# A change to a kernel

A Trainium2 kernel in raw Bass. Each change is traced through the code before it is run; then its result is given, and at the end why.

## The inputs

From the reference program:

~~~python
kernel_name = 'mk_adj_resnorm_d2_adj_r2_7d6f2f'
~~~

The reference program's inputs, by name, type and shape:

~~~text
x: float32 [2048, 512]
adj: float32 [2048, 2048]
L0_gnn_W_seq: float32 [512, 512]
L0_gnn_a1: float32 [32]
L0_gnn_a2: float32 [32]
L0_gnn_W_out: float32 [512, 512]
L0_gnn_b_out: float32 [512]
L1_gnn_W: float32 [8, 512, 64]
L1_gnn_a1: float32 [8, 64]
L1_gnn_a2: float32 [8, 64]
L1_gnn_W1: float32 [256, 512]
L1_gnn_b1: float32 [256]
L1_gnn_W2: float32 [128, 256]
L1_gnn_b2: float32 [128]
L1_gnn_W3: float32 [256, 128]
L1_gnn_b3: float32 [256]
L1_gnn_W4: float32 [512, 256]
L1_gnn_b4: float32 [512]
~~~

## The kernel

This version passes the check below. Parts that the changes do not touch are left out, as marked.

~~~python
from contextlib import ExitStack
import concourse.bass as bass
from concourse import mybir
ds = bass.ds
P = 128
N = 2048
D = 512
T = N // P
KT = D // P
PARTS = 3
UNITS = 16
MASK_SLOTS = 8
STEP_SLOTS = 4
AHEAD = 5
THR_AT, HIGH_AT, MIDDLE_AT, BUILD_AT = 9, 10, 14, (4, 11, 15)
BANKS = 8
BIG = 2.0 ** 80
TIE = 60.0
MINUS8 = 0xB8B8B8B8
LIFT = 64.0
EPS = 1e-5
class Layer:
    def __init__(self, name, heads, body_units, vector_tiles, whole_tiles):
        self.name = name
        self.H = heads
        self.DH = D // heads
        self.C = self.DH + 1
        self.W = heads * N // UNITS
        self.NI = self.W // P
        self.per_bank = self.NI // BANKS
        self.UH = UNITS // heads
        self.PT = T // self.UH
        self.TILE = 2 * PARTS * self.C
        self.SB = body_units
        self.Q = UNITS // body_units
        self.vector_tiles = vector_tiles
        self.whole_tiles = whole_tiles
        self.scalar_tiles = [t for t in range(T) if t not in vector_tiles]
    def head(self, q, s):
        return self.SB // self.UH * q + s // self.UH
    def pack_slot(self, s):
        return s // self.UH % 2
    def half(self, s):
        return s % self.UH
L0 = Layer("l0", 16, 2, (5, 11), tuple(range(0, T, 2)))
L1 = Layer("l1", 8, 4, (), ())
LAYERS = (L0, L1)
def gat_kernel(nc, xT, x, adjT, w_seq, a1_0, a2_0, w_out, b_out, w_heads, a1_1, a2_1,
               w1T, b1, w2T, b2, w3T, b3, w4T, b4, out, rows, x1_keep):
    dt = mybir.dt
    ALU = mybir.AluOpType
    ACT = mybir.ActivationFunctionType
    X = mybir.AxisListType.X
    f32, bf16, f8, u32 = dt.float32, dt.bfloat16, dt.float8e4, dt.uint32
    RMAX = bass.bass_isa.ReduceOp.max
    ctx = ExitStack()
    with ctx:
        def sb(name, shape, dtype):
            return ctx.enter_context(nc.sbuf_tensor(name, shape, dtype))
        def sem(name):
            return ctx.enter_context(nc.semaphore(name))
        near8 = sb("near8", [P, T, N], f8)
# ... lines 63 to 65 left out
        w_proj = sb("w_proj", [P, 2, KT, D], f32)
# ... lines 67 to 75 left out
        b3_sb = sb("b3_sb", [P, 2], f32)
        ident = sb("ident", [P, P], f32)
        wa = sb("wa", [P, 2, KT, 32], f32)
        ab = sb("ab", [P, T * 32], f32)
        tmp = sb("tmp", [P, T * 16], f32)
        tmp2 = sb("tmp2", [P, T * 16], f32)
        bmax_part = sb("bmax_part", [P, 16], f32)
        bmax = sb("bmax", [P, 16], f32)
        BB = sb("BB", [P, T * 16 * 2], f32)
        ww = sb("ww", [P, T * 16 * 2], f32)
        thr = sb("thr", [P, T * 16 * 2], f32)
        thr_unit = sb("thr_unit", [P, 2, 2, T], f32)
        prod = sb("prod", [P, 1056], f32)
        steps = sb("steps", [P, STEP_SLOTS, N], f8)
        step_v = sb("step_v", [P, N], f8)
        num = sb("num", [P, 1056], f32)
        den = sb("den", [P, 528], f32)
# ... lines 93 to 97 left out
        RING0, ROW0 = 0, MASK_SLOTS * 2 * L0.W
# ... lines 99 to 101 left out
        ARENA = PACK0 + 2 * 2 * T * L0.TILE
        ROW_AT = {"l0": ROW0, "l1": ROW1}
        PACK_AT = {"l0": PACK0, "l1": PACK1}
        arena = sb("arena", [P, ARENA // 4], f32)
        flat = arena[:, :]
        adj_in = flat[:, 0:2 * N].rearrange("p (s n) -> p s n", s=2)
        wprod = flat[:, 2 * N:3 * N]
        a_bc = flat[:, 3 * N:4 * N].rearrange("p (v n) -> p v n", v=4)
        resid = flat[:, 0:T * D].rearrange("p (t d) -> p t d", t=T)
        scT = flat[0:32, 13312:13312 + N]
        TMP = T * D
# ... lines 113 to 119 left out
        psum = ctx.enter_context(nc.psum_tensor("psum", [P, BANKS, 512], f32))
        x_in = [sem(f"x_in_{c}") for c in range(4)]
        w_in = [sem(f"w_in_{i}") for i in range(3)]
        a_in = sem("a_in")
        const_in = sem("const_in")
        net_in = sem("net_in")
        adj_in_done = [sem(f"adj_in_done_{i}") for i in range(2)]
        adj_made = sem("adj_made")
        ident_step = sem("ident_step")
        dve_order = sem("dve_order")
        pe_gate = sem("pe_gate")
        act_gate = sem("act_gate")
        dve_gate = sem("dve_gate")
        S = {}
        for lay in LAYERS:
# ... lines 135 to 152 left out
        x1_turned = sem("x1_turned")
        x1_copied = sem("x1_copied")
        x1_out = sem("x1_out")
# ... lines 156 to 170 left out
        def bb(lay):
            return BB[:, 0:T * lay.H * 2].rearrange("p (t h m) -> p t h m", t=T, m=2)
        def wv(lay):
            return ww[:, 0:T * lay.H * 2].rearrange("p (h t m) -> p h t m", t=T, m=2)
        def thrv(lay):
            return thr[:, 0:T * lay.H * 2].rearrange("p (h m t) -> p h m t", t=T, m=2)
        def abv(lay):
            return ab[:, 0:T * 2 * lay.H].rearrange("p (t c) -> p t c", t=T)
        def prodv(lay):
            return prod[:, 0:lay.PT * 2 * lay.C].rearrange("p (t m c) -> p t m c", t=lay.PT, m=2)
        def masks(lay, slot, m):
            o = (slot * 2 + m) * lay.W
            return flat.bitcast(f8)[:, o:o + lay.W]
        def row(lay, slot):
            o = ROW_AT[lay.name] // 4 + slot * lay.W
            return flat[:, o:o + lay.W]
        def pack(lay, slot):
            o = PACK_AT[lay.name] // 2 + slot * T * lay.TILE
            return flat.bitcast(bf16)[:, o:o + T * lay.TILE].rearrange(
                "p (t m r c) -> p t m r c", t=T, m=2, r=PARTS)
        def bank_out(lay, it, m0, m1):
            c = PARTS * lay.C
            o = (it % lay.per_bank) * 2 * c
            return psum[:, it // lay.per_bank, o + m0 * c:o + m1 * c]
        def near(lay, s, t):
            return near8[:, t, lay.half(s) * lay.W:(lay.half(s) + 1) * lay.W]
        def v_bank(lay, t):
            return 4 + t % 3 if lay is L0 else 6
        BLOCK = 3
        FREED = T - BLOCK
        block = ctx.enter_context(nc.Block())
        @block.sync
        def _(sp):
            def store_rows(lay):
                sp.wait_ge(S[lay.name, "scores_copied"], 4)
                sp.dma_start(rows[0:lay.H, :], scT[0:lay.H, :]).then_inc(S[lay.name, "a_rows_out"], 16)
            def load_rows(lay):
                units = rows[0:lay.H, :].rearrange("h (g n) -> (h g) n", g=lay.UH)
                def unit(q, s):
                    sp.dma_start(row(lay, s), units[ds(2 * q + s, 1), :].partition_broadcast(P))\
                        .then_inc(S[lay.name, f"row_loaded{s}"], 16)
                sp.wait_ge(S[lay.name, "a_rows_out"], 16)
                for s in range(2):
                    unit(0, s)
                with sp.Fori(1, UNITS // 2, 1) as q:
                    for s in range(2):
                        sp.wait_ge(S[lay.name, "masks_made"], 32 * q + (T * s - T + T + STEP_SLOTS))
                        unit(q, s)
            sp.dma_start(w_proj[:, 0, :, :], w_seq.rearrange("(k p) n -> p k n", p=P)).then_inc(w_in[0], 16)
            for v, src in enumerate((a1_0, a2_0)):
                sp.dma_start(a_bc[:, v, 0:L0.DH], src.partition_broadcast(P)).then_inc(a_in, 16)
            for c in range(4):
                sp.dma_start(featT[:, 4 * c:4 * c + 4, :, :].rearrange("p t k n -> p (t k n)"),
                             xT[:, c, :]).then_inc(x_in[c], 16)
            for v, src in enumerate((a1_1, a2_1)):
                sp.dma_start(a_bc[:, 2 + v, :], src.partition_broadcast(P)).then_inc(a_in, 16)
            sp.dma_start(w_proj[:, 1, :, :], w_heads.rearrange("(k p) n -> p k n", p=P)).then_inc(w_in[1], 16)
            for t in range(T):
                if t >= 2:
                    sp.wait_ge(adj_made, t - 1)
                sp.dma_start(adj_in[:, t % 2, :], adjT[t * P:(t + 1) * P, :])\
                    .then_inc(adj_in_done[t % 2], 16)
                if t == 2:
                    store_rows(L0)
            for dst, src in ((b_out_sb[:, :], b_out.partition_broadcast(P)),
                             (b1_sb[:, :], b1), (b2_sb[:, :], b2), (b3_sb[:, :], b3)):
                sp.dma_start(dst, src).then_inc(const_in, 16)
            sp.wait_ge(S["l0", "v_ready"], T)
            sp.dma_start(w_proj[:, 0, :, :], w_out.rearrange("(k p) n -> p k n", p=P)).then_inc(w_in[2], 16)
            load_rows(L0)
            sp.wait_ge(S["l0", "acc_ready"], BANKS * UNITS)
            for t in range(T):
                if t >= 2:
                    sp.wait_ge(resid_in[t % 2], 16 * (t // 2))
                sp.dma_start(resid[:, t, :], x[t * P:(t + 1) * P, :]).then_inc(resid_in[t % 2], 16)
            with sp.Fori(0, T // 2, 1) as q:
                for s in range(2):
                    sp.wait_ge(x1_made, 2 * q + (s + 1))
                    sp.dma_start(x1_keep[ds(2 * q + s, 1), :, :].rearrange("o p d -> p (o d)"),
                                 resid[:, ds(2 * q + s, 1), :].rearrange("p o d -> p (o d)"))\
                        .then_inc(x1_out, 16)
            store_rows(L1)
            sp.wait_ge(S["l1", "v_ready"], T)
            for dst, src in ((w1_sb, w1T.rearrange("(k p) n -> p k n", p=P)),
                             (w2_sb, w2T.rearrange("(k p) n -> p k n", p=P)),
                             (w3_sb, w3T),
                             (w4_sb, w4T.rearrange("(k p) n -> p k n", p=P)),
                             (b4_sb, b4.partition_broadcast(P))):
                sp.dma_start(dst, src).then_inc(net_in, 16)
            sp.wait_ge(x1_out, 16 * T)
            sp.wait_ge(x1_turned, T)
            load_rows(L1)
            sp.wait_ge(S["l1", "acc_ready"], BANKS * UNITS)
            for t in range(T):
                if t >= 2:
# ... lines 266 to 286 left out
        def _(act):
            def exps(lay):
                n = lay.name
                act.wait_ge(S[n, "exps_ready"], 2)
                nc.scalar.activation(BB[:, 0:T * lay.H * 2], BB[:, 0:T * lay.H * 2], ACT.Exp)\
                    .then_inc(S[n, "exps_made"], 1)
                nc.scalar.activation(ww[:, 0:T * lay.H * 2], ww[:, 0:T * lay.H * 2], ACT.Exp)\
                    .then_inc(S[n, "exps_made"], 1)
            def copy_v(lay, t):
                act.wait_ge(S[lay.name, "v_ready"], t + 1)
                nc.scalar.activation(vals[:, t, :], psum[:, v_bank(lay, t), :], ACT.Copy)\
                    .then_inc(S[lay.name, "v_copied"], 1)
            def part_of(lay, slot, g):
                return pack(lay, slot)[:, g * lay.PT:(g + 1) * lay.PT]
            def high(lay, slot, g, n_made):
                act.wait_ge(S[lay.name, "x_made"], n_made)
                nc.scalar.activation(part_of(lay, slot, g)[:, :, :, 0, :], prodv(lay), ACT.Copy)\
                    .then_inc(S[lay.name, "hi_made"], 1)
            def middle(lay, slot, g, n_made):
                act.wait_ge(S[lay.name, "r_made"], n_made)
                nc.scalar.activation(part_of(lay, slot, g)[:, :, :, 1, :], prodv(lay), ACT.Copy)\
                    .then_inc(S[lay.name, "mid_made"], 1)
            def compares(lay):
                n = lay.name
                mine = lay.scalar_tiles
                for g in range(lay.UH):
                    high(lay, 0, g, g + 1)
                    middle(lay, 0, g, g + 1)
                def unit(q, s, build):
                    act.wait_ge(S[n, f"row_loaded{s % 2}"], 16 * (lay.SB // 2) * q + 16 * (s // 2 + 1))
                    act.wait_ge(S[n, "thr_made"], lay.SB * q + (s + 1))
                    for c, t in enumerate(mine):
                        before = mine[c - STEP_SLOTS]
                        back = 0 if c >= STEP_SLOTS else T
                        act.wait_ge(S[n, "masks_made"],
                                    T * lay.SB * q + (T * s - back + before + 1 + T + STEP_SLOTS))
                        act.sem_inc(act_gate, 1)
                        nc.scalar.activation(steps[:, (c + s * len(mine)) % STEP_SLOTS, 0:lay.W],
                                             row(lay, s % 2), ACT.Sigmoid,
                                             bias=thr_unit[:, s % 2, 0, t:t + 1], scale=BIG, saturate=False)\
                            .then_inc(S[n, "step_made"], 1)
                        nxt = s + lay.UH
                        if build and t == HIGH_AT:
                            if lay.half(s) == 0 and not (isinstance(q, int) and q == 0 and s == 0):
                                act.wait_ge(S[n, "acc_ready"], BANKS * lay.SB * q + BANKS * s)
                            high(lay, lay.pack_slot(nxt), lay.half(s), lay.SB * q + (s + 1 + lay.UH))
                        if build and t == MIDDLE_AT:
                            middle(lay, lay.pack_slot(nxt), lay.half(s), lay.SB * q + (s + 1 + lay.UH))
                for s in range(lay.SB):
                    unit(0, s, True)
                with act.Fori(1, lay.Q - 1, 1) as q:
                    for s in range(lay.SB):
                        unit(q, s, True)
                for s in range(lay.SB):
                    unit(lay.Q - 1, s, s < lay.SB - lay.UH)
            for t in range(4):
                copy_v(L0, t)
            exps(L0)
            for t in range(4, T):
                copy_v(L0, t)
            act.wait_ge(S["l0", "a_rows_out"], 16)
            compares(L0)
            for t in range(-1, T + 7):
                if 0 <= t + 1 < T:
                    act.wait_ge(h_turned, t + 2)
                    nc.scalar.activation(hT[:, (t + 1) % 2, :, :],
# ... lines 353 to 362 left out
                if 0 <= t - 6 < T:
                    act.wait_ge(x1_turned, t - 5)
                    nc.scalar.activation(feat[:, t - 6, :], psum[:, 4 + (t - 6) % 2, :], ACT.Copy)\
                        .then_inc(x1_copied, 1)
                if 0 <= t - 7 < T:
                    copy_v(L1, t - 7)
            exps(L1)
            act.wait_ge(S["l1", "a_rows_out"], 16)
            act.wait_ge(x1_out, 16 * T)
            compares(L1)
            def enc_exp(t):
                act.wait_ge(min_made, t + 1)
                nc.scalar.activation(eb[:, t % 2, :], eb[:, t % 2, :], ACT.Exp).then_inc(exp_made, 1)
            def enc_copy(t):
                act.wait_ge(e_turned, t + 1)
                nc.scalar.activation(encT[:, t // 4 % 2, :, t % 4 * P:(t % 4 + 1) * P],
                                     psum[:, t % 2, :].rearrange("p (k n) -> p k n", k=KT),
                                     ACT.Copy).then_inc(e_copied, 1)
            def relu(c, i, dst, bank, bias):
                act.wait_ge(h_ready, 5 * c + i + 1)
                nc.scalar.activation(dst, psum[:, bank, :], ACT.Relu, bias=bias).then_inc(h_made, 1)
# ... lines 384 to 414 left out
        def _(dve):
            ordered = [0]
            def link(ins):
                ordered[0] += 1
                ins.then_inc(dve_order, 1)
                dve.wait_ge(dve_order, ordered[0])
            def scores_of_weights(lay, i):
                dve.wait_ge(w_in[i], 16)
                dve.wait_ge(a_in, 64)
                length = lay.DH if lay is L0 else D
                groups = KT * D // length
                for v in range(2):
                    link(nc.vector.tensor_tensor(
                        wprod.rearrange("p (g l) -> p g l", l=length),
                        w_proj[:, i, :, :].rearrange("p k n -> p (k n)").rearrange("p (g l) -> p g l", l=length),
                        a_bc[:, 2 * i + v, 0:length].unsqueeze(1).broadcast_to([P, groups, length]), ALU.mult))
                    last = nc.vector.tensor_reduce(
                        wa[:, i, :, v * lay.H:(v + 1) * lay.H],
                        wprod.rearrange("p (k h d) -> p k h d", k=KT, d=lay.DH), X, ALU.add)
                    if v == 0:
                        link(last)
                    else:
                        last.then_inc(S[lay.name, "wa_made"], 1)
            def copy_scores(lay, c):
                n = lay.name
                dve.wait_ge(S[n, "scores_ready"], c + 1)
                nc.vector.tensor_copy(scT[0:2 * lay.H, c * 512:(c + 1) * 512], psum[0:2 * lay.H, 7, :])\
                    .then_inc(S[n, "scores_copied"], 1)
            def factors(lay):
                n, H = lay.name, lay.H
                dve.wait_ge(S[n, "ab_ready"], 1)
                link(nc.vector.tensor_copy(ab[:, 0:T * 2 * H], psum[:, 3, 0:T * 2 * H]))
                a_v, b_v = abv(lay)[:, :, 0:H], abv(lay)[:, :, H:2 * H]
                nc.vector.tensor_reduce(bmax_part[:, 0:H], b_v.rearrange("p t h -> p h t"), X, ALU.max)\
                    .then_inc(S[n, "bmax_part_made"], 1)
                thr_t = thrv(lay).rearrange("p h m t -> p m t h")
                nc.vector.tensor_scalar(thr_t[:, 0], b_v, BIG, TIE, ALU.mult, ALU.add)
                link(nc.vector.tensor_scalar(thr_t[:, 1], b_v, -1.0, None, ALU.mult))
                dve.wait_ge(S[n, "bmax_made"], 1)
                tv = tmp[:, 0:T * H].rearrange("p (t h) -> p t h", t=T)
                tw = tmp2[:, 0:T * H].rearrange("p (t h) -> p t h", t=T)
                bm = bmax[:, 0:H].unsqueeze(1).broadcast_to([P, T, H])
                nc.vector.tensor_tensor(tv, b_v, bm, ALU.subtract)
                link(nc.vector.tensor_tensor(tw, a_v, bm, ALU.add))
                nc.vector.tensor_scalar(bb(lay)[:, :, :, 0], tv, 1.0, LIFT, ALU.mult, ALU.add)
                nc.vector.tensor_scalar(bb(lay)[:, :, :, 1], tv, 0.2, LIFT, ALU.mult, ALU.add)\
                    .then_inc(S[n, "exps_ready"], 1)
                w_t = wv(lay).rearrange("p h t m -> p m t h")
                nc.vector.tensor_scalar(w_t[:, 0], tw, 0.8, 0.0, ALU.mult, ALU.min)
                nc.vector.tensor_scalar(w_t[:, 1], tw, -0.8, 0.0, ALU.mult, ALU.min)\
                    .then_inc(S[n, "exps_ready"], 1)
            def convert_adj(t):
                dve.wait_ge(adj_in_done[t % 2], 16 * (t // 2 + 1))
                nc.vector.tensor_scalar(near8[:, t, :], adj_in[:, t % 2, :], 0.0, -1.0, ALU.is_gt, ALU.mult,
                                        saturate=False).then_inc(adj_made, 1)
            def attention(lay):
                n = lay.name
                mine, theirs = lay.vector_tiles, lay.scalar_tiles
                SB, UH = lay.SB, lay.UH
                def thresholds(q, s):
                    nc.vector.tensor_copy(
                        thr_unit[:, s % 2, :, :],
                        thrv(lay)[:, ds(lay.head(q, s), 1), :, :].rearrange("p o m t -> p (o m) t"))\
                        .then_inc(S[n, "thr_made"], 1)
                def build(head, slot, g, made, step):
                    tiles = slice(g * lay.PT, (g + 1) * lay.PT)
                    dst = pack(lay, slot)[:, tiles]
                    if step == 0:
                        b_h = bb(lay)[:, tiles, ds(head, 1), :].rearrange("p t o m -> p t (o m)")
                        v_h = vals[:, tiles, ds(head * lay.DH, lay.DH)]
                        nc.vector.tensor_tensor(
                            prodv(lay)[:, :, :, 0:lay.DH],
                            v_h.unsqueeze(2).broadcast_to([P, lay.PT, 2, lay.DH]),
                            b_h.unsqueeze(3).broadcast_to([P, lay.PT, 2, lay.DH]), ALU.mult)
                        nc.vector.tensor_copy(prodv(lay)[:, :, :, lay.DH], b_h)\
                            .then_inc(S[n, "x_made"], 1)
                    elif step == 1:
                        dve.wait_ge(S[n, "hi_made"], made)
                        nc.vector.tensor_tensor(prodv(lay), prodv(lay), dst[:, :, :, 0, :], ALU.subtract)\
                            .then_inc(S[n, "r_made"], 1)
                    else:
                        dve.wait_ge(S[n, "mid_made"], made)
                        nc.vector.tensor_tensor(dst[:, :, :, 2, :], prodv(lay), dst[:, :, :, 1, :],
                                                ALU.subtract).then_inc(S[n, "lo_made"], 1)
                def mask(q, s, t):
                    slot = t % MASK_SLOTS
                    first = isinstance(q, int) and q == 0 and s == 0
                    if t < MASK_SLOTS and t + MASK_SLOTS >= FREED:
                        if not first:
                            dve.wait_ge(S[n, "acc_ready"], BANKS * SB * q + BANKS * s)
                    else:
                        done = max(BLOCK, t - MASK_SLOTS + 1) if t >= MASK_SLOTS \
                            else t + MASK_SLOTS + 1 - FREED
                        dve.wait_ge(S[n, "mask_slots_free"],
                                    SB * FREED * q + (FREED * s + done + MASK_SLOTS))
                    if t in mine:
                        c = mine.index(t)
                        dve.sem_inc(dve_gate, 1)
                        nc.vector.tensor_scalar(step_v[:, 0:lay.W], row(lay, s % 2),
                                                thr_unit[:, s % 2, 1, t:t + 1],
                                                None, ALU.is_ge, saturate=False)\
                            .then_inc(S[n, "compare_made"], 1)
                        dve.wait_ge(S[n, "compare_made"], SB * len(mine) * q + (len(mine) * s + c + 1))
                        src = step_v[:, 0:lay.W]
                    else:
                        c = theirs.index(t)
                        dve.wait_ge(S[n, "step_made"], SB * len(theirs) * q + (len(theirs) * s + c + 1))
                        src = steps[:, (c + s * len(theirs)) % STEP_SLOTS, 0:lay.W]
                    last = nc.vector.tensor_tensor(masks(lay, slot, 0).bitcast(u32), src.bitcast(u32),
                                                   near(lay, s, t).bitcast(u32), ALU.bitwise_and)
                    if t not in lay.whole_tiles:
                        last = nc.vector.scalar_tensor_tensor(
                            out=masks(lay, slot, 1).bitcast(u32), in0=src.bitcast(u32), scalar=MINUS8,
                            in1=near(lay, s, t).bitcast(u32), op0=ALU.bitwise_xor, op1=ALU.bitwise_and)
                    last.then_inc(S[n, "masks_made"], 1)
                c = PARTS * lay.C
                per = lay.per_bank * 2
# ... lines 532 to 537 left out
                def normalise(q, s, step):
# ... lines 539 to 555 left out
                    else:
                        nc.vector.tensor_tensor(
                            feat[:, tiles, ds(lay.head(q, s) * lay.DH, lay.DH)],
                            dn[:, :, 0:lay.DH], rc.unsqueeze(2).broadcast_to([P, lay.NI, lay.DH]),
                            ALU.mult).then_inc(S[n, "hid_made"], 1)
                def unit(q, s, last=False):
                    first = isinstance(q, int) and q == 0 and s == 0
                    before = (q, s - 1) if s else (q - 1, SB - 1)
                    dve.wait_ge(S[n, f"row_loaded{s % 2}"], 16 * (SB // 2) * q + 16 * (s // 2 + 1))
                    share = s + UH
                    for t in range(T):
                        if t == AHEAD and not first:
                            for b in range(BANKS):
                                drain_bank(*before, b)
                        mask(q, s, t)
                        if not first and 0 <= t - AHEAD < 4:
                            normalise(*before, t - AHEAD)
                        if t == THR_AT and not (last and s == SB - 1):
                            thresholds(*((q, s + 1) if s + 1 < SB else (q + 1, 0)))
                        if t in BUILD_AT and not (last and share >= SB):
                            build(lay.head(q, share), lay.pack_slot(share), lay.half(s),
                                  SB * q + (s + 1 + UH), BUILD_AT.index(t))
                dve.sem_inc(S[n, "masks_made"], T + STEP_SLOTS)
                dve.sem_inc(S[n, "acc_free"], BANKS)
                dve.wait_ge(S[n, "exps_made"], 2)
                thresholds(0, 0)
                dve.wait_ge(S[n, "v_copied"], T)
                for g in range(UH):
                    if g:
                        dve.wait_ge(S[n, "lo_made"], g)
                    for step in range(3):
                        build(0, 0, g, g + 1, step)
                dve.wait_ge(S[n, "thr_made"], 1)
# ... lines 589 to 599 left out
            scores_of_weights(L0, 0)
            for c in range(4):
                copy_scores(L0, c)
            for t in range(2):
                convert_adj(t)
            factors(L0)
            scores_of_weights(L1, 1)
            for t in range(2, T):
                convert_adj(t)
            attention(L0)
            dve.wait_ge(const_in, 64)
# ... lines 611 to 617 left out
            def stat(t):
                link(nc.vector.bn_stats(stats[:, t % 2, :], resid[:, t, :]))
                return nc.vector.bn_aggr(mv[:, t, :], stats[:, t % 2, :])
# ... lines 621 to 629 left out
            def variances(g, made):
                nc.vector.tensor_scalar(std[:, 4 * g:4 * g + 4], mv[:, 4 * g:4 * g + 4, 1], EPS, None, ALU.add)\
                    .then_inc(made, 1)
# ... lines 633 to 656 left out
            def enc_min(t):
                if t >= 2:
                    dve.wait_ge(enc_made, t - 1)
                nc.vector.tensor_scalar(eb[:, t % 2, :], feat[:, t, :], 0.0, None, ALU.min)\
                    .then_inc(min_made, 1)
            def enc_end(t):
                dve.wait_ge(exp_made, t + 1)
                nc.vector.scalar_tensor_tensor(out=feat[:, t, :], in0=eb[:, t % 2, :], scalar=-1.0,
                                               in1=feat[:, t, :], op0=ALU.add, op1=ALU.max)\
                    .then_inc(enc_made, 1)
            def enc(c):
                for t in range(4 * c, 4 * c + 4):
                    enc_min(t)
                    if t > 4 * c:
                        enc_end(t - 1)
                enc_end(4 * c + 3)
# ... lines 673 to 695 left out
        def _(pe):
            def score_chunk(lay, c):
                i = LAYERS.index(lay)
                if c:
                    pe.wait_ge(S[lay.name, "scores_copied"], c)
                for k in range(KT):
                    last = nc.tensor.matmul(psum[0:2 * lay.H, 7, :].rearrange("p (t n) -> p t n", t=4),
                                            wa[:, i, k, 0:2 * lay.H], featT[:, 4 * c:4 * c + 4, k, :],
                                            start=(k == 0), stop=(k == KT - 1))
                last.then_inc(S[lay.name, "scores_ready"], 1)
            def turn_scores(lay):
                H = lay.H
                pe.wait_ge(S[lay.name, "scores_copied"], 4)
                for t in range(T):
                    last = nc.tensor.transpose(psum[:, 3, t * 2 * H:(t + 1) * 2 * H],
                                               scT[0:2 * H, t * P:(t + 1) * P], ident[0:2 * H, 0:2 * H])
                last.then_inc(S[lay.name, "ab_ready"], 1)
            def v_of(lay, t):
                i = LAYERS.index(lay)
                ahead = 3 if lay is L0 else 1
                if t >= ahead:
                    pe.wait_ge(S[lay.name, "v_copied"], t - ahead + 1)
                for k in range(KT):
                    last = nc.tensor.matmul(psum[:, v_bank(lay, t), :], featT[:, t, k, :],
                                            w_proj[:, i, k, :], start=(k == 0), stop=(k == KT - 1))
                last.then_inc(S[lay.name, "v_ready"], 1)
            def attention(lay):
                n = lay.name
                SB = lay.SB
                pe.wait_ge(S[n, "v_copied"], T)
                pe.wait_ge(S[n, "bmax_part_made"], 1)
                pe.sem_inc(S[n, "mask_slots_free"], MASK_SLOTS)
                def masks_wait(q, s, t):
                    pe.wait_ge(S[n, "masks_made"],
                               T * SB * q + (T * s + t + 1 + T + STEP_SLOTS))
                    pe.sem_inc(pe_gate, 1)
                def products(s, t, it):
                    at = slice(it * P, (it + 1) * P)
                    first = t == 0 and it % lay.per_bank == 0
                    src = pack(lay, lay.pack_slot(s))[:, t].rearrange("p m r c -> p m (r c)")
                    if t in lay.whole_tiles:
                        nc.tensor.matmul(bank_out(lay, it, 0, 2),
                                         masks(lay, t % MASK_SLOTS, 0)[:, at],
                                         src.rearrange("p m c -> p (m c)"),
                                         start=first, stop=(t == T - 1), skip_group_check=True)
                        return nc.tensor.matmul(bank_out(lay, it, 1, 2), near(lay, s, t)[:, at],
                                                src[:, 1, :], start=False, stop=(t == T - 1),
                                                skip_group_check=True)
                    for m in range(2):
                        last = nc.tensor.matmul(bank_out(lay, it, m, m + 1),
                                                masks(lay, t % MASK_SLOTS, m)[:, at], src[:, m, :],
                                                start=(first and m == 0), stop=(t == T - 1),
                                                skip_group_check=True)
                    return last
                with pe.Fori(0, lay.Q, 1) as q:
                    for s in range(SB):
                        pe.wait_ge(S[n, "lo_made"], SB * q + lay.UH * (s // lay.UH + 1))
                        pe.sem_inc(pe_gate, 1)
                        masks_wait(q, s, BLOCK - 1)
                        for b in range(BANKS):
                            pe.wait_ge(S[n, "acc_free"], SB * BANKS * q + (BANKS * s + b + 1))
                            pe.sem_inc(pe_gate, 1)
                            for t in range(BLOCK):
                                for it in range(b * lay.per_bank, (b + 1) * lay.per_bank):
                                    last = products(s, t, it)
                        last.then_inc(S[n, "mask_slots_free"], BLOCK)
                        for t in range(BLOCK, T - BLOCK):
                            masks_wait(q, s, t)
                            for it in range(lay.NI):
                                last = products(s, t, it)
                            last.then_inc(S[n, "mask_slots_free"], 1)
                        masks_wait(q, s, T - 1)
                        for b in range(BANKS):
                            for t in range(T - BLOCK, T):
                                for it in range(b * lay.per_bank, (b + 1) * lay.per_bank):
                                    last = products(s, t, it)
                            last.then_inc(S[n, "acc_ready"], 1)
            def turn(t, bank, src):
                for k in range(KT):
                    last = nc.tensor.transpose(psum[:, bank, k * P:(k + 1) * P],
                                               src[:, t, k * P:(k + 1) * P], ident[:, :])
                return last
            pe.wait_ge(S["l0", "wa_made"], 1)
            pe.wait_ge(ident_step, 2)
            for c in range(4):
                pe.wait_ge(x_in[c], 16)
                score_chunk(L0, c)
            v_of(L0, 0)
            turn_scores(L0)
            for t in range(1, T):
                v_of(L0, t)
            attention(L0)
            pe.wait_ge(S["l0", "hid_made"], UNITS)
            pe.wait_ge(S["l0", "acc_free"], BANKS * UNITS + BANKS)
            pe.wait_ge(w_in[2], 16)
            for t in range(-1, T + 7):
                if 0 <= t + 1 < T:
                    if t >= 1:
                        pe.wait_ge(h_copied, t)
# ... lines 795 to 803 left out
                if 0 <= t - 6 < T:
                    pe.wait_ge(x1_made, t - 5)
                    if t >= 8:
                        pe.wait_ge(x1_copied, t - 7)
                    turn(t - 6, 4 + (t - 6) % 2, resid).then_inc(x1_turned, 1)
                if 0 <= t - 7 < T:
                    pe.wait_ge(x1_copied, t - 6)
                    v_of(L1, t - 7)
                    if (t - 7) % 4 == 3:
                        score_chunk(L1, (t - 7) // 4)
            pe.wait_ge(y_made, T)
            turn_scores(L1)
            attention(L1)
            pe.wait_ge(S["l1", "acc_free"], BANKS * UNITS + BANKS)
            pe.wait_ge(net_in, 80)
            def turn_enc(t):
                pe.wait_ge(enc_made, t + 1)
                if t >= 2:
                    pe.wait_ge(e_copied, t - 1)
                turn(t, t % 2, feat).then_inc(e_turned, 1)
# ... lines 824 to 863 left out
def kernel(x, adj, L0_gnn_W_seq, L0_gnn_a1, L0_gnn_a2, L0_gnn_W_out, L0_gnn_b_out, L1_gnn_W, L1_gnn_a1,
# ... lines 865 to 869 left out
    def flat(a, *shape):
        return np.ascontiguousarray(np.asarray(a)).reshape(*shape)
    def turned(a):
        return np.ascontiguousarray(np.asarray(a).T)
    def columns(a, n):
        return np.ascontiguousarray(np.asarray(a).reshape(n, 128).T)
# ... lines 876 to 889 left out
    args = [nc.dram_tensor(n, a.shape, mb.dt.from_np(a.dtype), kind="ExternalInput").ap()
            for n, a in arrays.items()]
    out = nc.dram_tensor("out", (T, P, D), mb.dt.float32, kind="ExternalOutput").ap()
    rows = nc.dram_tensor("rows", (16, N), mb.dt.float32).ap()
    x1_keep = nc.dram_tensor("x1_keep", (T, P, D), mb.dt.float32).ap()
# ... lines 895 to 898 left out
~~~

## The check

Each version is built for the chip and then run in the instruction-level simulator with its race detector on. The run must end, and the outputs must be finite and agree with the reference within bounds. A version can fail by a data race, a semaphore race, a deadlock, NaN or inf, wrong values, a read of memory that it has not written, or a refusal by the build. The simulator fills memory that was never written with NaN and refuses most reads of bytes that still belong to an earlier tile.

## Change 1, to the kernel above

~~~diff
--- before.py
+++ after.py
@@ -10,15 +10,22 @@
 PARTS = 3
 UNITS = 16
 MASK_SLOTS = 8
-STEP_SLOTS = 4
+STEP_SLOTS = 6
 AHEAD = 5
 THR_AT, HIGH_AT, MIDDLE_AT, BUILD_AT = 9, 10, 14, (4, 11, 15)
 BANKS = 8
+ADJ_SLOTS = 4
+MASKS0 = 2 * T
 BIG = 2.0 ** 80
 TIE = 60.0
 MINUS8 = 0xB8B8B8B8
 LIFT = 64.0
 EPS = 1e-5
+def slot_rounds(count, slots):
+    rounds = -(-count // slots)
+    slot = [i for r in range(rounds) for i in range(count // rounds + (r < count % rounds))]
+    last = [max(j for j in range(i - count, i) if slot[j % count] == slot[i]) for i in range(count)]
+    return slot, last
 class Layer:
     def __init__(self, name, heads, body_units, vector_tiles, whole_tiles):
         self.name = name
@@ -36,13 +43,14 @@
         self.vector_tiles = vector_tiles
         self.whole_tiles = whole_tiles
         self.scalar_tiles = [t for t in range(T) if t not in vector_tiles]
+        self.step_slot, self.step_last = slot_rounds(len(self.scalar_tiles) * body_units, STEP_SLOTS)
     def head(self, q, s):
         return self.SB // self.UH * q + s // self.UH
     def pack_slot(self, s):
         return s // self.UH % 2
     def half(self, s):
         return s % self.UH
-L0 = Layer("l0", 16, 2, (5, 11), tuple(range(0, T, 2)))
+L0 = Layer("l0", 16, 2, (4, 9, 14), tuple(range(0, T, 2)))
 L1 = Layer("l1", 8, 4, (), ())
 LAYERS = (L0, L1)
 def gat_kernel(nc, xT, x, adjT, w_seq, a1_0, a2_0, w_out, b_out, w_heads, a1_1, a2_1,
@@ -76,9 +84,11 @@
         b3_sb = sb("b3_sb", [P, 2], f32)
         ident = sb("ident", [P, P], f32)
         wa = sb("wa", [P, 2, KT, 32], f32)
-        ab = sb("ab", [P, T * 32], f32)
-        tmp = sb("tmp", [P, T * 16], f32)
-        tmp2 = sb("tmp2", [P, T * 16], f32)
+        steps = sb("steps", [P, STEP_SLOTS, N], f8)
+        before_steps = steps[:, STEP_SLOTS - 2:, :].rearrange("p s n -> p (s n)").bitcast(f32)
+        ab = before_steps[:, 0:T * 32]
+        tmp = before_steps[:, T * 32:T * 48]
+        tmp2 = before_steps[:, T * 48:T * 64]
         bmax_part = sb("bmax_part", [P, 16], f32)
         bmax = sb("bmax", [P, 16], f32)
         BB = sb("BB", [P, T * 16 * 2], f32)
@@ -86,7 +96,6 @@
         thr = sb("thr", [P, T * 16 * 2], f32)
         thr_unit = sb("thr_unit", [P, 2, 2, T], f32)
         prod = sb("prod", [P, 1056], f32)
-        steps = sb("steps", [P, STEP_SLOTS, N], f8)
         step_v = sb("step_v", [P, N], f8)
         num = sb("num", [P, 1056], f32)
         den = sb("den", [P, 528], f32)
@@ -104,9 +113,9 @@
         PACK_AT = {"l0": PACK0, "l1": PACK1}
         arena = sb("arena", [P, ARENA // 4], f32)
         flat = arena[:, :]
-        adj_in = flat[:, 0:2 * N].rearrange("p (s n) -> p s n", s=2)
-        wprod = flat[:, 2 * N:3 * N]
-        a_bc = flat[:, 3 * N:4 * N].rearrange("p (v n) -> p v n", v=4)
+        adj_in = flat[:, 0:ADJ_SLOTS * N].rearrange("p (s n) -> p s n", s=ADJ_SLOTS)
+        wprod = flat[:, ROW0 // 4:ROW0 // 4 + N]
+        a_bc = flat[:, ROW0 // 4 + N:ROW0 // 4 + 2 * N].rearrange("p (v n) -> p v n", v=4)
         resid = flat[:, 0:T * D].rearrange("p (t d) -> p t d", t=T)
         scT = flat[0:32, 13312:13312 + N]
         TMP = T * D
@@ -120,10 +129,10 @@
         psum = ctx.enter_context(nc.psum_tensor("psum", [P, BANKS, 512], f32))
         x_in = [sem(f"x_in_{c}") for c in range(4)]
         w_in = [sem(f"w_in_{i}") for i in range(3)]
-        a_in = sem("a_in")
+        a_in = [sem(f"a_in_{i}") for i in range(2)]
         const_in = sem("const_in")
         net_in = sem("net_in")
-        adj_in_done = [sem(f"adj_in_done_{i}") for i in range(2)]
+        adj_in_done = [sem(f"adj_in_done_{i}") for i in range(ADJ_SLOTS)]
         adj_made = sem("adj_made")
         ident_step = sem("ident_step")
         dve_order = sem("dve_order")
@@ -195,7 +204,7 @@
         def near(lay, s, t):
             return near8[:, t, lay.half(s) * lay.W:(lay.half(s) + 1) * lay.W]
         def v_bank(lay, t):
-            return 4 + t % 3 if lay is L0 else 6
+            return 4 + t % 3 if lay is L0 else 6 if t < 12 else 4 + t % 2
         BLOCK = 3
         FREED = T - BLOCK
         block = ctx.enter_context(nc.Block())
@@ -204,40 +213,45 @@
             def store_rows(lay):
                 sp.wait_ge(S[lay.name, "scores_copied"], 4)
                 sp.dma_start(rows[0:lay.H, :], scT[0:lay.H, :]).then_inc(S[lay.name, "a_rows_out"], 16)
-            def load_rows(lay):
+            def load_row(lay, q, s):
                 units = rows[0:lay.H, :].rearrange("h (g n) -> (h g) n", g=lay.UH)
-                def unit(q, s):
-                    sp.dma_start(row(lay, s), units[ds(2 * q + s, 1), :].partition_broadcast(P))\
-                        .then_inc(S[lay.name, f"row_loaded{s}"], 16)
+                sp.dma_start(row(lay, s), units[ds(2 * q + s, 1), :].partition_broadcast(P))\
+                    .then_inc(S[lay.name, f"row_loaded{s}"], 16)
+            def first_rows(lay):
                 sp.wait_ge(S[lay.name, "a_rows_out"], 16)
                 for s in range(2):
-                    unit(0, s)
+                    load_row(lay, 0, s)
+            def later_rows(lay):
                 with sp.Fori(1, UNITS // 2, 1) as q:
                     for s in range(2):
-                        sp.wait_ge(S[lay.name, "masks_made"], 32 * q + (T * s - T + T + STEP_SLOTS))
-                        unit(q, s)
+                        sp.wait_ge(S[lay.name, "masks_made"], 2 * T * q + (T * s - T + MASKS0))
+                        load_row(lay, q, s)
             sp.dma_start(w_proj[:, 0, :, :], w_seq.rearrange("(k p) n -> p k n", p=P)).then_inc(w_in[0], 16)
             for v, src in enumerate((a1_0, a2_0)):
-                sp.dma_start(a_bc[:, v, 0:L0.DH], src.partition_broadcast(P)).then_inc(a_in, 16)
+                sp.dma_start(a_bc[:, v, 0:L0.DH], src.partition_broadcast(P)).then_inc(a_in[0], 16)
             for c in range(4):
                 sp.dma_start(featT[:, 4 * c:4 * c + 4, :, :].rearrange("p t k n -> p (t k n)"),
                              xT[:, c, :]).then_inc(x_in[c], 16)
-            for v, src in enumerate((a1_1, a2_1)):
-                sp.dma_start(a_bc[:, 2 + v, :], src.partition_broadcast(P)).then_inc(a_in, 16)
-            sp.dma_start(w_proj[:, 1, :, :], w_heads.rearrange("(k p) n -> p k n", p=P)).then_inc(w_in[1], 16)
             for t in range(T):
-                if t >= 2:
-                    sp.wait_ge(adj_made, t - 1)
-                sp.dma_start(adj_in[:, t % 2, :], adjT[t * P:(t + 1) * P, :])\
-                    .then_inc(adj_in_done[t % 2], 16)
-                if t == 2:
+                if t >= ADJ_SLOTS:
+                    sp.wait_ge(adj_made, t - ADJ_SLOTS + 1)
+                sp.dma_start(adj_in[:, t % ADJ_SLOTS, :], adjT[t * P:(t + 1) * P, :])\
+                    .then_inc(adj_in_done[t % ADJ_SLOTS], 16)
+                if t == 5:
+                    sp.dma_start(w_proj[:, 1, :, :], w_heads.rearrange("(k p) n -> p k n", p=P))\
+                        .then_inc(w_in[1], 16)
+                    for v, src in enumerate((a1_1, a2_1)):
+                        sp.dma_start(a_bc[:, 2 + v, :], src.partition_broadcast(P)).then_inc(a_in[1], 16)
+                if t == 7:
                     store_rows(L0)
+            sp.wait_ge(S["l1", "wa_made"], 1)
+            first_rows(L0)
             for dst, src in ((b_out_sb[:, :], b_out.partition_broadcast(P)),
                              (b1_sb[:, :], b1), (b2_sb[:, :], b2), (b3_sb[:, :], b3)):
                 sp.dma_start(dst, src).then_inc(const_in, 16)
             sp.wait_ge(S["l0", "v_ready"], T)
             sp.dma_start(w_proj[:, 0, :, :], w_out.rearrange("(k p) n -> p k n", p=P)).then_inc(w_in[2], 16)
-            load_rows(L0)
+            later_rows(L0)
             sp.wait_ge(S["l0", "acc_ready"], BANKS * UNITS)
             for t in range(T):
                 if t >= 2:
@@ -250,6 +264,9 @@
                                  resid[:, ds(2 * q + s, 1), :].rearrange("p o d -> p (o d)"))\
                         .then_inc(x1_out, 16)
             store_rows(L1)
+            sp.wait_ge(x1_out, 16 * T)
+            sp.wait_ge(x1_turned, T)
+            first_rows(L1)
             sp.wait_ge(S["l1", "v_ready"], T)
             for dst, src in ((w1_sb, w1T.rearrange("(k p) n -> p k n", p=P)),
                              (w2_sb, w2T.rearrange("(k p) n -> p k n", p=P)),
@@ -257,9 +274,7 @@
                              (w4_sb, w4T.rearrange("(k p) n -> p k n", p=P)),
                              (b4_sb, b4.partition_broadcast(P))):
                 sp.dma_start(dst, src).then_inc(net_in, 16)
-            sp.wait_ge(x1_out, 16 * T)
-            sp.wait_ge(x1_turned, T)
-            load_rows(L1)
+            later_rows(L1)
             sp.wait_ge(S["l1", "acc_ready"], BANKS * UNITS)
             for t in range(T):
                 if t >= 2:
@@ -316,12 +331,13 @@
                     act.wait_ge(S[n, f"row_loaded{s % 2}"], 16 * (lay.SB // 2) * q + 16 * (s // 2 + 1))
                     act.wait_ge(S[n, "thr_made"], lay.SB * q + (s + 1))
                     for c, t in enumerate(mine):
-                        before = mine[c - STEP_SLOTS]
-                        back = 0 if c >= STEP_SLOTS else T
+                        use = c + s * len(mine)
+                        last = lay.step_last[use]
+                        last_tile = last // len(mine) * T + mine[last % len(mine)]
                         act.wait_ge(S[n, "masks_made"],
-                                    T * lay.SB * q + (T * s - back + before + 1 + T + STEP_SLOTS))
+                                    T * lay.SB * q + (last_tile + 1 + MASKS0))
                         act.sem_inc(act_gate, 1)
-                        nc.scalar.activation(steps[:, (c + s * len(mine)) % STEP_SLOTS, 0:lay.W],
+                        nc.scalar.activation(steps[:, lay.step_slot[use], 0:lay.W],
                                              row(lay, s % 2), ACT.Sigmoid,
                                              bias=thr_unit[:, s % 2, 0, t:t + 1], scale=BIG, saturate=False)\
                             .then_inc(S[n, "step_made"], 1)
@@ -339,14 +355,14 @@
                         unit(q, s, True)
                 for s in range(lay.SB):
                     unit(lay.Q - 1, s, s < lay.SB - lay.UH)
-            for t in range(4):
+            for t in range(8):
                 copy_v(L0, t)
             exps(L0)
-            for t in range(4, T):
+            for t in range(8, T):
                 copy_v(L0, t)
             act.wait_ge(S["l0", "a_rows_out"], 16)
             compares(L0)
-            for t in range(-1, T + 7):
+            for t in range(-1, T + 6):
                 if 0 <= t + 1 < T:
                     act.wait_ge(h_turned, t + 2)
                     nc.scalar.activation(hT[:, (t + 1) % 2, :, :],
@@ -364,9 +380,12 @@
                     act.wait_ge(x1_turned, t - 5)
                     nc.scalar.activation(feat[:, t - 6, :], psum[:, 4 + (t - 6) % 2, :], ACT.Copy)\
                         .then_inc(x1_copied, 1)
-                if 0 <= t - 7 < T:
+                if 0 <= t - 7 < 12:
                     copy_v(L1, t - 7)
+            for t in range(12, 15):
+                copy_v(L1, t)
             exps(L1)
+            copy_v(L1, 15)
             act.wait_ge(S["l1", "a_rows_out"], 16)
             act.wait_ge(x1_out, 16 * T)
             compares(L1)
@@ -420,7 +439,7 @@
                 dve.wait_ge(dve_order, ordered[0])
             def scores_of_weights(lay, i):
                 dve.wait_ge(w_in[i], 16)
-                dve.wait_ge(a_in, 64)
+                dve.wait_ge(a_in[i], 32)
                 length = lay.DH if lay is L0 else D
                 groups = KT * D // length
                 for v in range(2):
@@ -464,8 +483,9 @@
                 nc.vector.tensor_scalar(w_t[:, 1], tw, -0.8, 0.0, ALU.mult, ALU.min)\
                     .then_inc(S[n, "exps_ready"], 1)
             def convert_adj(t):
-                dve.wait_ge(adj_in_done[t % 2], 16 * (t // 2 + 1))
-                nc.vector.tensor_scalar(near8[:, t, :], adj_in[:, t % 2, :], 0.0, -1.0, ALU.is_gt, ALU.mult,
+                s = t % ADJ_SLOTS
+                dve.wait_ge(adj_in_done[s], 16 * (t // ADJ_SLOTS + 1))
+                nc.vector.tensor_scalar(near8[:, t, :], adj_in[:, s, :], 0.0, -1.0, ALU.is_gt, ALU.mult,
                                         saturate=False).then_inc(adj_made, 1)
             def attention(lay):
                 n = lay.name
@@ -499,6 +519,10 @@
                 def mask(q, s, t):
                     slot = t % MASK_SLOTS
                     first = isinstance(q, int) and q == 0 and s == 0
+                    if t in mine:
+                        last_tile = T * s + (mine[mine.index(t) - 1] - (T if t == mine[0] else 0))
+                        dve.wait_ge(S[n, "masks_made"], T * SB * q + (last_tile + 1 + MASKS0))
+                        dve.sem_inc(dve_gate, 1)
                     if t < MASK_SLOTS and t + MASK_SLOTS >= FREED:
                         if not first:
                             dve.wait_ge(S[n, "acc_ready"], BANKS * SB * q + BANKS * s)
@@ -519,7 +543,7 @@
                     else:
                         c = theirs.index(t)
                         dve.wait_ge(S[n, "step_made"], SB * len(theirs) * q + (len(theirs) * s + c + 1))
-                        src = steps[:, (c + s * len(theirs)) % STEP_SLOTS, 0:lay.W]
+                        src = steps[:, lay.step_slot[c + s * len(theirs)], 0:lay.W]
                     last = nc.vector.tensor_tensor(masks(lay, slot, 0).bitcast(u32), src.bitcast(u32),
                                                    near(lay, s, t).bitcast(u32), ALU.bitwise_and)
                     if t not in lay.whole_tiles:
@@ -575,7 +599,7 @@
                         if t in BUILD_AT and not (last and share >= SB):
                             build(lay.head(q, share), lay.pack_slot(share), lay.half(s),
                                   SB * q + (s + 1 + UH), BUILD_AT.index(t))
-                dve.sem_inc(S[n, "masks_made"], T + STEP_SLOTS)
+                dve.sem_inc(S[n, "masks_made"], MASKS0)
                 dve.sem_inc(S[n, "acc_free"], BANKS)
                 dve.wait_ge(S[n, "exps_made"], 2)
                 thresholds(0, 0)
@@ -600,11 +624,13 @@
             scores_of_weights(L0, 0)
             for c in range(4):
                 copy_scores(L0, c)
-            for t in range(2):
+                for t in ((0,), (1, 2), (3, 4), (5, 6))[c]:
+                    convert_adj(t)
+            factors(L0)
+            for t in range(7, 10):
                 convert_adj(t)
-            factors(L0)
             scores_of_weights(L1, 1)
-            for t in range(2, T):
+            for t in range(10, T):
                 convert_adj(t)
             attention(L0)
             dve.wait_ge(const_in, 64)
@@ -712,8 +738,8 @@
                 last.then_inc(S[lay.name, "ab_ready"], 1)
             def v_of(lay, t):
                 i = LAYERS.index(lay)
-                ahead = 3 if lay is L0 else 1
-                if t >= ahead:
+                ahead = 3 if lay is L0 else 1 if t < 12 else 2
+                if t >= ahead and not (lay is L1 and t in (12, 13)):
                     pe.wait_ge(S[lay.name, "v_copied"], t - ahead + 1)
                 for k in range(KT):
                     last = nc.tensor.matmul(psum[:, v_bank(lay, t), :], featT[:, t, k, :],
@@ -727,7 +753,7 @@
                 pe.sem_inc(S[n, "mask_slots_free"], MASK_SLOTS)
                 def masks_wait(q, s, t):
                     pe.wait_ge(S[n, "masks_made"],
-                               T * SB * q + (T * s + t + 1 + T + STEP_SLOTS))
+                               T * SB * q + (T * s + t + 1 + MASKS0))
                     pe.sem_inc(pe_gate, 1)
                 def products(s, t, it):
                     at = slice(it * P, (it + 1) * P)
@@ -775,20 +801,25 @@
                     last = nc.tensor.transpose(psum[:, bank, k * P:(k + 1) * P],
                                                src[:, t, k * P:(k + 1) * P], ident[:, :])
                 return last
+            pe.wait_ge(w_in[0], 16)
+            pe.wait_ge(x_in[0], 16)
+            v_of(L0, 0)
+            v_of(L0, 1)
             pe.wait_ge(S["l0", "wa_made"], 1)
+            for c in range(4):
+                if c:
+                    pe.wait_ge(x_in[c], 16)
+                score_chunk(L0, c)
+                v_of(L0, 2 + c)
             pe.wait_ge(ident_step, 2)
-            for c in range(4):
-                pe.wait_ge(x_in[c], 16)
-                score_chunk(L0, c)
-            v_of(L0, 0)
             turn_scores(L0)
-            for t in range(1, T):
+            for t in range(6, T):
                 v_of(L0, t)
             attention(L0)
             pe.wait_ge(S["l0", "hid_made"], UNITS)
             pe.wait_ge(S["l0", "acc_free"], BANKS * UNITS + BANKS)
             pe.wait_ge(w_in[2], 16)
-            for t in range(-1, T + 7):
+            for t in range(-1, T + 6):
                 if 0 <= t + 1 < T:
                     if t >= 1:
                         pe.wait_ge(h_copied, t)
@@ -806,13 +837,18 @@
                     if t >= 8:
                         pe.wait_ge(x1_copied, t - 7)
                     turn(t - 6, 4 + (t - 6) % 2, resid).then_inc(x1_turned, 1)
-                if 0 <= t - 7 < T:
+                if 0 <= t - 7 < 12:
                     pe.wait_ge(x1_copied, t - 6)
                     v_of(L1, t - 7)
                     if (t - 7) % 4 == 3:
                         score_chunk(L1, (t - 7) // 4)
+            pe.wait_ge(x1_copied, T)
+            score_chunk(L1, 3)
+            v_of(L1, 12)
             pe.wait_ge(y_made, T)
             turn_scores(L1)
+            for t in range(13, T):
+                v_of(L1, t)
             attention(L1)
             pe.wait_ge(S["l1", "acc_free"], BANKS * UNITS + BANKS)
             pe.wait_ge(net_in, 80)
~~~

### Trace

1. Hunks in order, contents only.
- Constants: `STEP_SLOTS` 4 to 6; new `ADJ_SLOTS = 4`, `MASKS0 = 32`, `slot_rounds`. The line `THR_AT, HIGH_AT, MIDDLE_AT, BUILD_AT = 9, 10, 14, (4, 11, 15)` is unchanged context.
- `Layer`: `step_slot`, `step_last`; L0's vector tiles (5, 11) become (4, 9, 14).
- SBUF: `ab`, `tmp`, `tmp2` become views of the last two slots of `steps`.
- Arena: `adj_in` gets four slots; `wprod`, `a_bc` move to `ROW0`.
- Semaphores: `a_in` split in two, four `adj_in_done`.
- `v_bank`: L1 tiles 12 to 15 use banks 4 and 5.
- SP: `load_rows` split in `first_rows` and `later_rows`, loads reordered, a wait on L1's `wa_made`.
- ACT: step slots and their waits from the tables; `copy_v` and `exps` reordered.
- DVE: per-layer `a_in` wait, four-slot conversion, a self wait in `mask`, conversions interleaved with score copies.
- PE: `v_of` started early, L1's last chunk and values moved behind the loop.

2. SBUF space. `steps` grows from 8192 to 12288 bytes per partition; `ab` (2048), `tmp` (1024) and `tmp2` (1024) go. The net is zero. The view holds 2 * 2048 bytes = 1024 floats, and its three parts end at 512, 768 and 1024. It fits exactly.

3. Can ACT overwrite `ab` or `tmp` while `factors(L0)` uses them? Steps in slots 4 and 5 come after `act.wait_ge(S[n, "thr_made"], ...)`. DVE issues `thresholds(0, 0)` only after `dve.wait_ge(S[n, "exps_made"], 2)`, and the exps wait for `exps_ready` 2, raised by the readers of `tmp` and `tmp2`. The reads of `ab` stand before those, behind links. Closed.

4. Arena in floats: `adj_in` 0 to 8192, `wprod` 8192 to 10240, `a_bc` 10240 to 12288, `scT` 13312 to 15360. The L0 rows take 8192 to 12288, so the first row loads overwrite `wprod` and `a_bc`. Are those dead? SP has `sp.wait_ge(S["l1", "wa_made"], 1)`, which the last reduce of `scores_of_weights(L1, 1)` raises; the multiply before it is linked. Closed. The mask ring over `adj_in` is written by DVE after all conversions and after its waits on `exps_made` and `thr_made`. Closed.

5. Does the four-slot adjacency pipeline advance? Loads 0 to 3 are free; t=4 waits `adj_made` 1, t=7 waits 4, t=15 waits 12. DVE converts 0 after chunk 0, 1 and 2 after chunk 1, 3 and 4 after chunk 2, 5 and 6 after chunk 3. SP's `store_rows(L0)` behind load 7 needs `scores_copied` 4, which needs conversion 4 only. Conversion 6 needs load 6, already issued. The L1 weights go out at t=5, before DVE asks for them after conversion 9. Each `adj_in_done` has one DMA in flight, since load t+4 waits for conversion t. No cycle.

6. PE start: `v_of` 0, 1, 2 fill banks 4, 5, 6; tile 3 waits `v_copied` 1, tile 5 waits 3. Tile 4 needs `x_in[1]`, waited at c=1. ACT copies eight tiles before `exps(L0)`; PE gives tiles 6 and 7 after `turn_scores`, asking for `v_copied` 4 and 5. The exps need `ab_ready`, given before tile 6. No cycle, and banks 3 and 7 are not touched by these values.

7. `slot_rounds(26, 6)` for L0: 13 scalar tiles times 2 units. Rounds = 5, of sizes 6, 5, 5, 5, 5. Slots run 0..5, then 0..4 four times. For use 0, last = -5; -5 // 13 = -1 and -5 % 13 = 8, `mine[8]` = 10, so `last_tile` = -6 and the wait is 27 at q=0. For use 5, last = -21, giving -32 + `mine[5]` = -26, wait 7; at q=1 it is 39, the mask of the previous trip's use 5 (tile 6: 32 + 7). For use 6, last = 0, wait 33, tile 0. Distances are at least five uses, and `MASKS0` keeps the values positive. Closed.

8. DVE's new wait: t=4 gives 14 - 16 = -2, value 31 at q=0, met by 32. t=9 gives 4, value 37, met once mask 4 is finished. Closed.

9. What else hangs on which tiles are scalar? ACT's pack work lies inside `for c, t in enumerate(mine):`, with `if build and t == HIGH_AT` and `if build and t == MIDDLE_AT`. L0's `mine` is now 0, 1, 2, 3, 5, 6, 7, 8, 10, 11, 12, 13, 15. `HIGH_AT` = 10 is in it. `MIDDLE_AT` = 14 is not, because 14 is a vector tile. Before, vector tiles 5 and 11 left both in. So is `middle(...)` ever emitted in an L0 unit? No line in `unit` calls it otherwise.

10. Follow the first L0 unit, q=0, s=0, SB=2, UH=1. The prologue on ACT issues `high(lay, 0, 0, 1)` and `middle(lay, 0, 0, 1)`, so `hi_made` = 1 and `mid_made` = 1. DVE's prologue build waits for 1 and passes, raising `lo_made` to 1. At t=4 DVE does build step 0; ACT after tile 10 does `high`, waiting `x_made` 2, so `hi_made` = 2. At t=11 DVE step 1 passes and raises `r_made` to 2. At t=15, `BUILD_AT.index(15)` = 2, and DVE runs `dve.wait_ge(S[n, "mid_made"], made)` with made = 2*0 + (0+1+1) = 2. `mid_made` stays at 1; its only printed increment is in `middle`.

11. Can anything release it? ACT goes on to unit 1 but never calls `middle` at tile 14; it then stalls on `masks_made`. PE finishes unit 0 from the masks issued before the build, then waits for `lo_made` 2, which DVE's blocked step 2 would give. SP waits on later masks. `drain_bank` and `normalise` are partly left out, but they run on DVE, which is stopped. The stall holds on every schedule.

12. Remaining places: L1 has no vector tiles, so its tile 14 still triggers `middle`. Its banks 4 and 5 for values 12 and 13 follow `pe.wait_ge(x1_copied, T)`, which frees both turning banks; tiles 14 and 15 wait `v_copied` 13 and 14. ACT copies 12 to 14 before `exps(L1)`, and PE issues `turn_scores(L1)` before tile 13. None of this is reached.

13. Weighing: storage reuse and the reordered prologue close on the quoted waits. The certain fault is the dropped `middle` for L0: DVE waits for `mid_made` 2 in the first unit for ever. No earlier race or build refusal was found in printed lines. The forecast is a deadlock.

Verdict before the run: it deadlocks (chance of passing: 2 in 100).

### Result

The version deadlocked.

~~~text
DeadlockException: Deadlock detected!
simulate(): machine quiescent with 7 timeline(s) still parked — deadlock:
  The program has branches, so an instruction said to be still to come may never run.
  Core 0: DVE is stuck at I-1919 (TensorTensor, kernel.py:517): l0_mid_made (Sem135) is 1 and must be >= 2. Everything found on this core that adds to it has run; ACT I-362 (Activation, kernel.py:322) is the last in program order.
  Core 0: PL is stuck at I-320 (PartitionAllReduce, kernel.py:299): l1_bmax_part_made (Sem152) is 0 and must be >= 1. DVE I-2914 (TensorReduce, kernel.py:467) would add 1, but comes 547 instructions after I-1919, where DVE is stuck.
  Core 0: PE is stuck at I-5533 (EventSemaphore, just after kernel.py:771): l0_lo_made (Sem136) is 1 and must be >= 2. DVE I-1919 (TensorTensor, kernel.py:517) would add 1, but DVE is stuck at it; 4 more instructions would add to it.
  Core 0: ACT is stuck at I-424 (EventSemaphore, just before kernel.py:340): l0_masks_made (Sem142) is 48 and must be >= 49. DVE I-1923 (TensorTensor, kernel.py:547) would add 1, but comes 2 instructions after I-1919, where DVE is stuck; 79 more instructions would add to it.
  Core 0: SP is stuck at I-8126 (FusedRegOps, just before kernel.py:218): l0_masks_made (Sem142) is 48 and must be >= 64. DVE I-1923 (TensorTensor, kernel.py:547) would add 1, but comes 2 instructions after I-1919, where DVE is stuck; 79 more instructions would add to it.
~~~

## Trying a fix

Steps 9 and 10 found this fault. In the message DVE needs `l0_mid_made` 2 and has 1; ACT I-362 is the prologue's `middle`. `MIDDLE_AT` = 14 became an L0 vector tile, so it must move to a scalar tile of both layers. `HIGH_AT` = 10 still is one.

~~~diff
--- before.py
+++ after.py
@@ -13,5 +13,5 @@
 STEP_SLOTS = 6
 AHEAD = 5
-THR_AT, HIGH_AT, MIDDLE_AT, BUILD_AT = 9, 10, 14, (4, 11, 15)
+THR_AT, HIGH_AT, MIDDLE_AT, BUILD_AT = 9, 10, 13, (4, 11, 15)
 BANKS = 8
 ADJ_SLOTS = 4
~~~

Tile 13 is scalar in both layers. ACT reaches it with steps 11 to 13 issued, so DVE can finish mask 11 and raise `r_made`; `middle` then raises `mid_made` before build step 2 at tile 15. Counts and space stay the same. The remaining risk is a second fault in L0's later trips, in L1 or in left-out lines, all hidden by the first stall; the printed waits there recount well. Chance of passing: 88 in 100.

The patched version failed with a data race.

~~~text
RaceCondition: Single-core race (core 0)
WRITE(prod) without proper synchronization with prior op READ(prod) which is DVE instruction #885, but this WRITE is only synchronized with DVE instructions through #884.
Prior Instruction I-2955 : DVE TensorTensor wait:S[l1_mid_made]>=2 out=[dt.bfloat16@arena_set+15538:[[30912, 128], [195, 16], [1, 65]]] in=[dt.float32@prod_set:[[1056, 128], [1, 1040]], dt.bfloat16@arena_set+15473:[[30912, 128], [195, 16], [1, 65]]] op=AluOpType.subtract  update:S[l1_lo_made]++1
Current Instruction I-2978 : DVE TensorTensor out=[dt.float32@prod_set:[[1056, 128], [65, 16], [1, 64]]] in=[dt.float32@vals_set+64:[[8192, 128], [512, 8], [0, 2], [1, 64]], dt.float32@BB_set+2:[[512, 128], [16, 8], [1, 2], [0, 64]]] op=AluOpType.mult 
~~~

### A second try, on top of the first

The first fault is gone: L0 finishes and a race it hid shows in L1. I-2955, DVE #885, is the prologue's last build step 2 (it waits `mid_made` 2); it reads `prod`. I-2978 is step 0 at t=4 of the first unit and overwrites it, ordered only through #884. With four slots, ACT's step for tile 4 waited for mask 0, so `step_made` 5 also covered #885. `STEP_SLOTS = 6` broke that: use 4 now has last = -1 and waits for the initial 32. Later L1 units have the same gap, since their reuse reaches back to mask 14 or 15, before step 2. L0's `compare_made` wait at tile 4 covers it. Step 0 has to wait for every earlier `lo_made`: UH + SB*q + s. Waiting in `unit` spares the prologue, which already waits, and keeps six slots.

~~~diff
--- before.py
+++ after.py
@@ -598,4 +598,7 @@
                             thresholds(*((q, s + 1) if s + 1 < SB else (q + 1, 0)))
                         if t in BUILD_AT and not (last and share >= SB):
+                            if t == BUILD_AT[0]:
+                                dve.wait_ge(S[n, "lo_made"], SB * q + (s + UH))
+                                dve.sem_inc(dve_gate, 1)
                             build(lay.head(q, share), lay.pack_slot(share), lay.half(s),
                                   SB * q + (s + 1 + UH), BUILD_AT.index(t))
~~~

The prologue raises `lo_made` UH times and each unit's build once, so the wait asks for exactly the builds already issued: 2 in L1's first unit, 3 in the next. DVE raises them itself, so it cannot deadlock, and later increments follow the wait. Steps 1 and 2 keep their waits on ACT. The risk is another reuse that leaned on the four-slot chain, likely only in left-out drain or normalise lines. Chance of passing: 85 in 100.

The patched version passed the check.

The run confirms that `MIDDLE_AT` = 13 and the ordered step 0 together pass, so no other slot reuse failed; the patched version was not run on a chip. The first patch cures the deadlock and the second the race, and the two keep the whole change. Five masks stand between the two raced instructions, and nothing printed shows whether a chip would ever let them overlap. In L0 the new wait is redundant, since `compare_made` already orders it. Nothing shown proves a need for the added `dve_gate` increment.

## Why change 1 failed

The first rule comes from the code and the message: a wait needs enough increments. The old vector tiles `(5, 11)` left tile 14 to ACT in L0 and so protected `middle`. The Trainium skill's hang-debugging page names unsatisfiable semaphore waits as a cause of hangs, so a chip would hang too; not run.

The second rule comes from the code and the second message: a rewrite of `prod` must be ordered after its last read, program order on DVE not being taken as enough by the race detector. Before the change no `lo_made` wait stood there in a unit; the four-slot reuse of `steps` supplied that order by chance.

The trace in hindsight. The deadlock forecast was right, and by the real cause: step 9 decided it, and step 10 followed the count. The net-zero space sum, waits 27, 7, 33 and 39, 31 and 37, and the ranges up to 12288 hold on recount. Step 11 is confirmed: the printed 48 shows that all of unit 0's masks were made, and ACT's 49 is use 18, whose slot was last used for unit 1's tile 0. `drain_bank` and `normalise` are partly left out, but step 11 did not need them.

The deadlock hid a race in L1. Step 7 recounted the reuse of the step slots for L0, but the trace did not ask what else the old distance of four had ordered. The patched version passes, so the L1 reordering in step 12 was reached and holds in the check.

To carry over. When a change moves tiles from one engine's list to another's, check that every constant compared inside the loop over that list is still a member for each layer, and count the increments that those branches emit against the waits on the other engine. When a ring gains slots, its waits reach further back: look for other buffers that were ordered only through them.
